# A change to a kernel

A Trainium2 kernel in raw Bass. Each change is traced through the code before it is run; then its result is given, and at the end why.

## The inputs

From the reference program:

~~~python
kernel_name = 'mk_gnn_resnorm_d4_gnn_r8_68a773'
~~~

The reference program's inputs, by name, type and shape:

~~~text
x: float32 [6250, 128]
src: int32 [106250]
dst: int32 [106250]
edge_type_8: int32 [106250]
edge_weight: float32 [106250]
L0_gnn_coef1: float32 [8, 4]
L0_gnn_bases1: float32 [4, 128, 128]
L0_gnn_loopw1: float32 [128, 128]
L0_gnn_bias1: float32 [128]
L0_gnn_coef2: float32 [8, 4]
L0_gnn_bases2: float32 [4, 128, 128]
L0_gnn_loopw2: float32 [128, 128]
L0_gnn_bias2: float32 [128]
L0_gnn_coef3: float32 [8, 4]
L0_gnn_bases3: float32 [4, 128, 128]
L0_gnn_loopw3: float32 [128, 128]
L0_gnn_bias3: float32 [128]
L1_gnn_W: float32 [128, 256]
L1_gnn_b: float32 [128]
L2_gnn_w1: float32 [8, 128, 128]
L2_gnn_sl1: float32 [128, 128]
L2_gnn_b1: float32 [128]
L2_gnn_w2: float32 [8, 128, 128]
L2_gnn_sl2: float32 [128, 128]
L2_gnn_b2: float32 [128]
L3_gnn_W: float32 [128, 256]
L3_gnn_b: float32 [128]
~~~

## The kernel

This version passes the check below. Parts that the changes do not touch are left out, as marked.

~~~python
import concourse.bass as bass
from concourse import mybir
from contextlib import ExitStack
F32 = mybir.dt.float32
BF16 = mybir.dt.bfloat16
I32 = mybir.dt.int32
ALU = mybir.AluOpType
ACT = mybir.ActivationFunctionType
AX = mybir.AxisListType
DVE = mybir.EngineType.DVE
SP = mybir.EngineType.SP
D = 128
N_NODES = 6250
N_EDGES = 106250
N_RELS = 8
N_BASES = 4
WIN = 16
KEYS = WIN * N_RELS
HALF = 8
RING = 2 * HALF
BLOCKS = 8
BLOCK = 104
TILES = BLOCKS * BLOCK
TURNS = TILES // RING
CHUNK = 512
SUB = CHUNK // D
CHUNKS = -(-N_NODES // CHUNK)
NP = CHUNKS * CHUNK
LAST = N_NODES - (CHUNKS - 1) * CHUNK
LAG = 4
PARTS = 3
MAX_PASSES = -(-N_NODES // WIN)
FAR = 100000.0
EPS = 1e-5
BUCKET = 64
BUCKETS = NP // BUCKET
PADS = N_EDGES // D
ROW = D + 2
GROUP = 4
GROUPS = TILES // GROUP
DEEP = 8
ROUNDS = GROUPS // DEEP
SPAN = 2 * BUCKET
TRASH = TILES * D
MAX_SWEEPS = BUCKETS
BLOCK_EDGES = HALF * D
BLOCKS_OF = NP // D
PAD_BUCKET = -(-N_NODES // BUCKET)
NATURAL = KEYS + WIN
THRESHOLDS = NATURAL + D
REL, MEAN = "relational", "mean"
LAYERS = [
    dict(kind=REL, src="x", lin=0, add=("x",), norm=False),
    dict(kind=REL, src="h", lin=1, add=("h",), norm=False),
    dict(kind=REL, src="h", lin=2, add=("h", "x"), norm=True),
    dict(kind=MEAN, mean=0, weighted=True, norm=True),
    dict(kind=REL, src="x", lin=3, add=(), norm=False),
    dict(kind=REL, src="h", lin=4, add=("x",), norm=True),
    dict(kind=MEAN, mean=1, weighted=False, norm=True),
]
REL_BEFORE = [sum(x["kind"] == REL for x in LAYERS[:n]) for n in range(len(LAYERS) + 1)]
MEAN_BEFORE = [sum(x["kind"] == MEAN for x in LAYERS[:n]) for n in range(len(LAYERS) + 1)]
NORM_BEFORE = [sum(x["norm"] for x in LAYERS[:n]) for n in range(len(LAYERS) + 1)]
NORMS = sum(x["norm"] for x in LAYERS)
KEPT_BEFORE = [sum(not x["norm"] for x in LAYERS[:n]) for n in range(len(LAYERS) + 1)]
def chunk_loop(eng, step):
    with eng.Fori(0, CHUNKS // 4) as i:
        for j in range(4):
            step(i * 4 + j, j, i)
    for c in range(CHUNKS // 4 * 4, CHUNKS):
        step(c, c % 4, c // 4)
def edge_passes(eng, P, more, before, turn, opened=None, moved=None):
    with eng.If(more > 0):
        with eng.Fori(0, more) as p:
            if opened:
                opened(p)
            with eng.Fori(0, TURNS) as i:
                turn(i, eng.snap(P * (before * TURNS) + p * TURNS + i))
            if moved:
                moved(p)
def edge_chunks(nc, eng, P, more, before, turn, round_end, step, last):
    def rounds(c):
        start = eng.value_load(round_end[0:1, bass.ds(c, 1)], min_val=0, max_val=TURNS)
        end = eng.value_load(round_end[0:1, bass.ds(c + 1, 1)], min_val=0, max_val=TURNS)
        with eng.If(start < end):
            with eng.Fori(0, end - start) as n:
                i = nc.s_assert_within(start + n, min_val=0, max_val=TURNS - 1,
                                       skip_runtime_bounds_check_because="rounds before end, which is TURNS at most")
                turn(i, eng.snap(P * (before * TURNS) + more * TURNS + i))
        return end
# ... lines 91 to 98 left out
def sum_sweeps(eng, left, turn, moved=None):
    with eng.If(left > 0):
        with eng.Fori(0, left) as p:
            with eng.Fori(0, ROUNDS) as i:
                turn(i, eng.snap(p * ROUNDS + i))
            if moved:
                moved(p)
# ... lines 106 to 118 left out
def is_chunk(c):
    return type(c) is not int or 0 <= c < CHUNKS
def cols(c):
    return bass.ds(c * CHUNK, CHUNK)
def build(nc, x, x_cols, src, src_cols, dst, etype, weight_cols, coefs, bases, loops, rel_ws, mean_ws, biases, mean_biases, out):
    with ExitStack() as ctx:
        def sb(name, shape, dt=F32):
            return ctx.enter_context(nc.sbuf_tensor(name, shape, dt))
        def bank(name):
            return ctx.enter_context(nc.psum_tensor(name, [128, 512], F32))
        def sem(name):
            return ctx.enter_context(nc.semaphore(name))
        tables = [nc.dram_tensor(f"h_table{n}", (NP, D), F32, kind="Internal").ap() for n in range(2)]
        sorted_rows = nc.dram_tensor("sorted_rows", (2 * TILES * D + 4 * D, ROW), F32, kind="Internal").ap()
        bucket_flat = nc.dram_tensor("bucket_flat", (TILES * D,), I32, kind="Internal").ap()
        off_flat = nc.dram_tensor("off_flat", (TILES * D,), I32, kind="Internal").ap()
# ... lines 135 to 137 left out
        nodes = {"x": xT, "h": hT}
        edges_i = sb("edges_i", [D, 3, BLOCKS * D], I32)
        dst_i, type_i = (edges_i[0:BLOCK, n, :].rearrange("p (c e) -> p c e", e=D) for n in range(2))
        srcT_i = edges_i[:, 2, 0:TILES + RING]
# ... lines 142 to 148 left out
        posT = sb("posT", [D, TILES])
        pos_i = sb("pos_i", [D, TILES], I32)
        first_window = sb("first_window", [1, TILES], I32)
        window = sb("window", [1, TILES], I32)
        passes = sb("passes", [1, 2], I32)
        round_end = sb("round_end", [1, CHUNKS + 1], I32)
        tile_i = sb("tile_i", [BLOCK, BLOCKS], I32)
        tile_round = sb("tile_round", [BLOCK, BLOCKS])
        chunk_end = sb("chunk_end", [BLOCK, CHUNKS])
        begun = sb("begun", [BLOCK, CHUNKS, BLOCKS])
        begun_last = sb("begun_last", [BLOCK, CHUNKS])
        chunk_round = sb("chunk_round", [CHUNKS, 1])
        span_row = sb("span_row", [1, 2])
        span_i = sb("span_i", [1, 2], I32)
        ident = sb("ident", [128, 128])
        ones = sb("ones", [128, 128])
        iota = sb("iota", [128, THRESHOLDS + BUCKETS])
        eps = sb("eps", [128, 1])
        lane = sb("lane", [128, 1])
        unused_i = sb("unused_i", [128, 4], I32)
        near_lane = sb("near_lane", [128, 1])
        edge_of = sb("edge_of", [128, GROUPS])
        zero = sb("zero", [128, 2 * BLOCKS_OF])
        basis = sb("basis", [D, 3, N_BASES, D])
# ... lines 173 to 184 left out
        ring = sb("ring", [D, DEEP * GROUP * ROW])
        rows_in = ring[:, 0:RING * D].rearrange("p (s d) -> p s d", d=D)
# ... lines 187 to 197 left out
        bucket_of = edges_i[0:BUCKETS, 0:2, 0:BLOCK_EDGES // 2]
        bucket_hot = ring[0:BUCKETS, RING * D:RING * D + BLOCK_EDGES]
        ranked = ring[0:BUCKETS, RING * D + BLOCK_EDGES:RING * D + 2 * BLOCK_EDGES]
        run = sb("run", [D, BLOCK_EDGES])
        before = run[:, 0:HALF * BUCKETS].rearrange("p (s b) -> p s b", b=BUCKETS)
# ... lines 203 to 235 left out
        SUM = [bank("sum0"), bank("sum1")]
        MSG = [bank("msg0"), bank("msg1")]
        LIN = [bank("lin0"), bank("lin1")]
        IOTA = bank("iota_ps")
        AGG = bank("agg")
        COUNTED = LIN[0]
        consts_set = sem("consts_set")
        src_in, dst_in, type_in, wgt_in = sem("src_in"), sem("dst_in"), sem("type_in"), sem("wgt_in")
        weights_in, late_weights_in = sem("weights_in"), sem("late_weights_in")
        dve_step = sem("dve_step")
        src_cast, key_set, low_set = sem("src_cast"), sem("key_set"), sem("low_set")
        turned_in = sem("turned_in")
        tables_set = sem("tables_set")
        row_read = sem("row_read")
        passes_set = sem("passes_set")
        gathered = [sem(f"gathered{s}") for s in range(RING)]
        onehot_ready = [sem(f"onehot_ready{q}") for q in range(4)]
        summed = [sem(f"summed{q}") for q in range(4)]
        evacuated = [sem(f"evacuated{q}") for q in range(4)]
        messaged = [sem(f"messaged{h}") for h in range(2)]
        added = sem("added")
        pass_moved = sem("pass_moved")
        waits_passed = sem("waits_passed")
        window_set = sem("window_set")
        win_in = [sem(f"win_in{q}") for q in range(4)]
        src_flat_in, flats_set, flats_out = sem("src_flat_in"), sem("flats_set"), sem("flats_out")
        bucket_in = [sem(f"bucket_in{h}") for h in range(2)]
        bucket_used = [sem(f"bucket_used{h}") for h in range(2)]
        rank_step, ranked_set, pos_summed, pos_kept = sem("rank_step"), sem("ranked_set"), sem("pos_summed"), sem("pos_kept")
        totals_set, totals_in = sem("totals_set"), sem("totals_in")
# ... lines 266 to 301 left out
        rows_dma = [sem(f"rows_dma{j}") for j in range(2)]
        back_turned, x_kept = sem("back_turned"), sem("x_kept")
        block = ctx.enter_context(nc.Block())
        X_LOADS = ((0, 3), (3, 6), (6, 9), (9, CHUNKS))
        def dma_before(l, j):
            return l * len(range(j, CHUNKS, 2))
        OPENED = 16
        GATHER_PASS = 16 * TURNS
        def count(P, p, layers_before, i):
            return P * (layers_before * TURNS) + p * TURNS + i
        def apart(eng):
            eng.sem_inc(waits_passed, 1)
        def store(eng, l, c, j):
            eng.wait_ge(rows_ready, c + (l * CHUNKS + 5))
            if l < len(LAYERS) - 1:
                eng.dma_start(tables[l % 2][cols(c), :].rearrange("(k p) d -> p k d", p=D),
                              rows[:, j, :, :]).then_inc(rows_dma[j], 16)
            elif type(c) is int and c == CHUNKS - 1:
                eng.dma_start(out[c * CHUNK:N_NODES, :], rows[0:LAST, j, 0, :]).then_inc(rows_dma[j], 16)
            else:
                eng.dma_start(out[cols(c), :].rearrange("(k p) d -> p k d", p=D),
                              rows[:, j, :, :]).then_inc(rows_dma[j], 16)
        @block.sync
        def _(sp):
            block_of = "(c p e) -> p c e"
            sp.dma_start(dst_i, dst.rearrange(block_of, p=BLOCK, e=D)).then_inc(dst_in, 16)
            sp.dma_start(srcT_i, src_cols).then_inc(src_in, 16)
            sp.dma_start(type_i, etype.rearrange(block_of, p=BLOCK, e=D)).then_inc(type_in, 16)
            for n, (c, c_end) in enumerate(X_LOADS):
                sp.dma_start(xT[:, c * CHUNK:c_end * CHUNK], x_cols[:, c * CHUNK:c_end * CHUNK]).then_inc(x_in[n], 16)
            sp.wait_ge(key_set, 1)
            sp.dma_start(bucket_i, src[0:TILES * D].rearrange(block_of, p=BLOCK, e=D)).then_inc(src_flat_in, 16)
            sp.wait_ge(flats_set, 2)
            sp.dma_start(off_flat.rearrange(block_of, p=BLOCK, e=D), off_i).then_inc(flats_out, 16)
            sp.dma_start(bucket_flat.rearrange(block_of, p=BLOCK, e=D), bucket_i).then_inc(flats_out, 16)
            sp.wait_ge(flats_out, 32)
            def load_flat(row, to, landed, h, first):
                sp.dma_start(to[:, h, :], row[bass.ds(first * D, to.shape[2])].partition_broadcast(to.shape[0]))\
                  .then_inc(landed[h], 16)
            with sp.Fori(0, 2 * TURNS) as n:
                for h in range(2):
                    sp.wait_ge(bucket_used[h], n + 1)
                    load_flat(bucket_flat, bucket_of, bucket_in, h, n * HALF + HALF // 2 * h)
            for h in range(2):
                sp.wait_ge(bucket_used[h], 2 * TURNS + 1)
            P = sp.value_load(passes[0:1, 0:1], min_val=1, max_val=MAX_PASSES)
            l = [x["kind"] for x in LAYERS].index(MEAN)
            for j in range(2):
                sp.wait_ge(rows_dma[j], 16 * dma_before(l, j) + 16)
            with sp.Fori(0, P) as p:
                sp.wait_ge(window_set, p + 1)
                apart(sp)
                with sp.Fori(0, TURNS) as i:
                    k = sp.snap(count(P, p, 0, i))
                    for h in range(2):
                        sp.wait_ge(near_ready[h], k + 1)
                        load_flat(off_flat, near_off, off_in, h, i * RING + HALF * h)
                        _, starts = nc.values_load_multi_w_load_instructions(
                            window[0:1, bass.ds(i * RING + HALF * h, HALF)], engines=[SP], min_val=0,
                            max_val=NP - WIN,
                            skip_runtime_bounds_check_because="starts are destinations, held to NP - WIN on the chip")
                        for s in range(HALF):
                            q = 2 * h + s // 4
                            if s % 4 == 0:
                                sp.wait_ge(expanded[q], k + 1)
                            sp.dma_start(win_rows[:, HALF * h + s, :],
                                         tables[(l - 1) % 2][bass.ds(starts[s], WIN), :]).then_inc(win_in[q], 16)
            sp.wait_ge(all_scattered, P + 1)
            apart(sp)
            sp.wait_ge(groups_set, 1)
            sweeps = sp.value_load(sweeps_i[0:1, 0:1], min_val=1, max_val=MAX_SWEEPS)
            with sp.Fori(0, sweeps) as p:
                n = sp.snap(p * GROUPS)
                for i in range(ROUNDS):
                    for g in range(DEEP):
                        G = DEEP * i + g
                        sp.wait_ge(grouped, n + (G + 1))
                        sp.dma_start(group_in[:, g, :, :].rearrange("p k c -> p (k c)"),
                                     sorted_rows[G * GROUP * D:(G + 1) * GROUP * D, :].rearrange("(p k) c -> p (k c)", k=GROUP))\
                          .then_inc(group_landed[g], 16)
            for j in range(2):
                sp.wait_ge(rows_dma[j], 16 * dma_before(len(LAYERS), j) + 16)
        @block.gpsimd
        def _(pool):
            nc.gpsimd.memset(ident[:, :], 0.0).then_inc(consts_set, 1)
            nc.gpsimd.memset(ones[:, :], 1.0).then_inc(consts_set, 1)
            nc.gpsimd.memset(eps[:, :], EPS).then_inc(consts_set, 1)
            nc.gpsimd.iota(iota[:, 0:KEYS].rearrange("p (r v) -> p r v", v=WIN), [[1, N_RELS], [N_RELS, WIN]],
                           base=0, channel_multiplier=0, allow_small_or_imprecise_dtypes=True).then_inc(consts_set, 1)
            nc.gpsimd.iota(iota[:, KEYS:KEYS + WIN], [[1, WIN]], base=0, channel_multiplier=0,
# ... lines 392 to 410 left out
            pool.wait_ge(src_in, 16)
            pool.wait_ge(passes_set, 1)
            P = pool.value_load(passes[0:1, 0:1], min_val=1, max_val=MAX_PASSES)
            more = pool.value_load(passes[0:1, 1:2], min_val=0, max_val=MAX_PASSES - 1)
            for l, layer in enumerate(LAYERS):
                r, m = REL_BEFORE[l], MEAN_BEFORE[l]
                if layer["kind"] == MEAN:
                    if m == 0:
# ... lines 419 to 421 left out
                        for q in range(4):
                            nc.gpsimd.indirect_dma_start(
                                out=sorted_rows, out_offset=bass.IndirectOffsetOnAxis(ap=unused_i[:, q:q + 1], axis=0),
                                in_=iota[:, 0:ROW], in_offset=None).then_inc(scattered[q], 16)
                        with pool.Fori(0, P) as p:
                            pool.wait_ge(place_set, p + 1)
                            apart(pool)
                            k = pool.snap(count(P, p, 0, 0))
                            for i in range(TURNS):
                                for q in range(4):
# ... lines 432 to 434 left out
                                    for s in range(4 * q, 4 * q + 4):
                                        t = RING * i + s
                                        nc.gpsimd.indirect_dma_start(
                                            out=sorted_rows, out_offset=bass.IndirectOffsetOnAxis(ap=pos_i[:, t:t + 1], axis=0),
                                            in_=scat[:, s, :], in_offset=None).then_inc(scattered[q], 16)
                            for q in range(4):
                                pool.wait_ge(scattered[q], p * (64 * TURNS) + (64 * TURNS + OPENED))
# ... lines 442 to 444 left out
                        with pool.Fori(0, sweeps) as p:
                            n = pool.snap(p * ROUNDS)
                            for i in range(ROUNDS):
                                for g in range(DEEP):
                                    G = DEEP * i + g
# ... lines 450 to 457 left out
                    for j in range(2):
                        pool.wait_ge(rows_dma[j], 16 * dma_before(l, j) + 16)
                    with pool.Fori(0, sweeps) as p:
                        n = pool.snap(sweeps * GROUPS + p * GROUPS)
                        for i in range(ROUNDS):
                            for g in range(DEEP):
                                G = DEEP * i + g
# ... lines 465 to 472 left out
                    continue
                rows_of = x if l == 0 else tables[(l - 1) % 2]
                if l:
                    for j in range(2):
                        pool.wait_ge(rows_dma[j], 16 * dma_before(l, j) + 16)
                with pool.Fori(0, P) as p:
                    pool.sem_inc(pass_opened, 1)
                    k = pool.snap(count(P, p, r, 0))
                    for i in range(TURNS):
                        for h in range(2):
                            pool.wait_ge(summed[2 * h + 1], k + (i + 1))
                            apart(pool)
                            for s in range(HALF * h, HALF * (h + 1)):
                                nc.gpsimd.indirect_dma_start(
                                    out=rows_in[:, s, :], out_offset=None, in_=rows_of[:, :],
                                    in_offset=bass.IndirectOffsetOnAxis(ap=srcT_i[:, i * RING + s:i * RING + s + 1], axis=0),
                                ).then_inc(gathered[s], 16)
                    with pool.If(p < more):
                        pool.wait_ge(summed[3], count(P, p, r, TURNS) + 1)
                        apart(pool)
                        for h in range(2):
                            pool.inc_swdge_sem(gathered[HALF * h:HALF * (h + 1)], [GATHER_PASS] * HALF, mode="sub")
        @block.scalar
        def _(act):
            act.sem_inc(evacuated[2], 1)
# ... lines 498 to 510 left out
            act.wait_ge(src_in, 16)
            act.activation(srcT[:, :], srcT_i, ACT.Copy).then_inc(src_cast, 1)
            for n, (tile, banks) in enumerate(((keyT, SUM), (offT, MSG))):
                for b in range(2):
# ... lines 515 to 525 left out
            def keep_x(stage, c, bank):
                act.wait_ge(back_turned, c + (stage * CHUNKS + 5))
                act.activation(xT[:, cols(c)], bank[:, :], ACT.Copy).then_inc(x_kept, 1)
            def start_acc(layer, c, j):
                act.wait_ge(acc_lin, c + (REL_BEFORE[LAYERS.index(layer)] * CHUNKS + 1))
                act.activation(acc[:, cols(c)], LIN[j % 2][:, :], ACT.Identity,
                               bias=bias[:, layer["lin"]:layer["lin"] + 1]).then_inc(acc_set, 1)
            act.wait_ge(passes_set, 1)
            act.wait_ge(round_ends_set, 1)
            P = act.value_load(passes[0:1, 0:1], min_val=1, max_val=MAX_PASSES)
            more = act.value_load(passes[0:1, 1:2], min_val=0, max_val=MAX_PASSES - 1)
            for l, layer in enumerate(LAYERS):
                rel = layer["kind"] == REL
                r = REL_BEFORE[l]
                if rel:
                    chunk_loop(act, lambda c, j, n: start_acc(layer, c, j))
                    def keep_pos(i):
                        act.wait_ge(pos_summed, i + (r * TURNS + 2))
                        act.activation(posT[:, bass.ds(i * HALF + r * (TURNS * HALF), HALF)], AGG[:, 0:HALF], ACT.Copy)\
                           .then_inc(pos_kept, 1)
                    def evacuate_ranking(i, k):
                        evacuate(i, k)
                        keep_pos(i)
                    def evacuate(i, k):
                        for h in range(2):
                            act.wait_ge(messaged[h], k + 1)
                            for q in (2 * h, 2 * h + 1):
                                act.wait_ge(summed[q], k + 1 + q % 2)
                                act.activation(
                                    sums[:, h, :, 4 * (q % 2):4 * (q % 2) + 4, :].rearrange("p r t v -> p t r v"),
                                    SUM[q % 2][:, :].rearrange("p (t r v) -> p t r v", t=4, v=WIN),
                                    ACT.Copy).then_inc(evacuated[q], 1)
                else:
                    m = MEAN_BEFORE[l]
                    def keep_own(c, n):
                        act.wait_ge(own_turned, n + (c + 1))
                        act.activation(hT[:, cols(c)], SUM[c % 2][:, :], ACT.Copy).then_inc(own_kept, 1)
                    def tags(k, i):
                        for q in range(4):
                            four = bass.ds(i * RING + 4 * q, 4)
                            act.wait_ge(scattered[q], k * 64 + OPENED)
                            act.activation(scat[:, 4 * q:4 * q + 4, D], srcT[:, four], ACT.Copy)
                            act.activation(scat[:, 4 * q:4 * q + 4, D + 1], dstT[:, four], ACT.Copy).then_inc(tagged[q], 1)
                    if m == 0:
                        act.wait_ge(lows_in, 2)
                        with act.Fori(0, P) as p:
                            for c in range(CHUNKS):
                                keep_own(c, p * CHUNKS)
                                with act.Fori(0, TURNS // CHUNKS) as u:
                                    i = u + TURNS // CHUNKS * c
                                    tags(act.snap(count(P, p, 0, i)), i)
                    else:
                        for c in range(CHUNKS):
                            keep_own(c, P * CHUNKS)
                def buffer_free(c, j, n):
                    act.wait_ge(rows_dma[j], n * 16 + (16 * dma_before(l, j) + 16))
                if not layer["norm"]:
                    def rows_out(c, j, n, end):
                        if is_chunk(c - 1):
                            act.wait_ge(turned, c + (l * CHUNKS + 2))
                            buffer_free(c - 1, 1 - j, n if j else n - 1)
                            act.activation(rows[:, 1 - j, :, :].rearrange("p k d -> p (k d)"), LIN[1 - j][:, :],
                                           ACT.Copy).then_inc(rows_ready, 1)
                        if is_chunk(c - 2):
                            store(act, l, c - 2, j)
# ... lines 591 to 595 left out
                def deviate(c, j):
                    act.wait_ge(var_ready, c + (n_norm * CHUNKS + 1))
                    act.activation(std[:, j, :], mv[:, j, :, 1], ACT.Sqrt, bias=eps[:, 0:1]).then_inc(std_ready, 1)
                def norm_step(c, j, n, end):
                    if is_chunk(c - 2):
                        deviate(c - 2, j)
                    if is_chunk(c - 3):
                        store(act, l, c - 3, 1 - j)
                        if not last_layer:
                            keep_x(n_norm, c - 3, AGG)
# ... lines 606 to 612 left out
        def _(pe):
# ... lines 614 to 626 left out
            def turn_table(tile, banks):
                for b in range(2):
                    for c in range(4):
                        last = nc.tensor.transpose(banks[b][:, c * BLOCK:(c + 1) * BLOCK], tile[:, 4 * b + c, :],
                                                   ident[0:BLOCK, 0:BLOCK])
                    last.then_inc(turned_in, 1)
# ... lines 633 to 640 left out
            turn_table(type_f, SUM)
            pe.wait_ge(passes_set, 1)
            turn_table(dst_f, MSG)
            pe.wait_ge(weights_in, 16 * 4)
            nc.tensor.matmul(AGG[:, 0:3 * N_RELS * N_BASES], ones[0:1, :], coef_row[:, :],
                             start=True, stop=True).then_inc(turned_in, 1)
            def back(layer, c, j):
                n = NORM_BEFORE[LAYERS.index(layer)]
                pe.wait_ge(rows_ready, c + (LAYERS.index(layer) * CHUNKS + 5))
                pe.wait_ge(x_kept, c + (n * CHUNKS + 2))
                for s in range(SUB):
                    last = nc.tensor.transpose(AGG[:, s * D:(s + 1) * D], rows[:, j, s, :], ident[:, :])
                last.then_inc(back_turned, 1)
            def own(layer, c, j):
                r = REL_BEFORE[LAYERS.index(layer)]
                pe.wait_ge(acc_set, c + (r * CHUNKS + 1))
                nc.tensor.matmul(LIN[j % 2][:, :], loop_w[:, layer["lin"], :],
                                 nodes[layer["src"]][:, cols(c)], start=True, stop=True).then_inc(acc_lin, 1)
            pe.wait_ge(round_ends_found, 1)
            pe.wait_ge(tables_set, 5)
# ... lines 661 to 666 left out
            P = pe.value_load(passes[0:1, 0:1], min_val=1, max_val=MAX_PASSES)
            more = pe.value_load(passes[0:1, 1:2], min_val=0, max_val=MAX_PASSES - 1)
            for l, layer in enumerate(LAYERS):
                rel = layer["kind"] == REL
                r = REL_BEFORE[l]
                if rel:
# ... lines 673 to 690 left out
                    if layer["lin"] < 3:
                        W = mix_w
                        pe.wait_ge(part, layer["lin"] + 1)
                    else:
                        W = rel_w[:, layer["lin"] - 3, :, :]
# ... lines 696 to 702 left out
                    def opened(p):
                        pe.wait_ge(pass_opened, P * r + p + 1)
                        apart(pe)
                    def sum_pos(i):
                        pe.wait_ge(ranked_set, i + (r * TURNS + 1))
                        pe.wait_ge(pos_kept, i + (r * TURNS + 1))
                        for t in range(HALF):
                            last = nc.tensor.matmul(AGG[:, t:t + 1], ranked[:, t * D:(t + 1) * D], ones[0:BUCKETS, 0:1],
                                                    start=True, stop=True)
                        last.then_inc(pos_summed, 1)
                    def messages_ranking(i, k):
                        messages(i, k)
                        sum_pos(i)
                    def messages(i, k):
                        for h in range(2):
                            for q in (2 * h, 2 * h + 1):
                                pe.wait_ge(onehot_ready[q], k + 1)
                                pe.wait_ge(evacuated[(q + 2) % 4], k + 1)
                                for t in range(4):
                                    pe.wait_ge(gathered[4 * q + t], i * 16 + (GATHER_PASS * r + 16))
                                    last = nc.tensor.matmul(SUM[q % 2][:, t * KEYS:(t + 1) * KEYS], rows_in[:, 4 * q + t, :],
                                                            onehot[:, 4 * q + t, :], start=True, stop=True)
                                last.then_inc(summed[q], 1)
                            for q in (2 * h, 2 * h + 1):
                                pe.wait_ge(evacuated[q], k + 1 + h)
                            pe.wait_ge(added, k * RING + HALF * h + HALF)
                            for n in range(N_RELS):
                                last = nc.tensor.matmul(MSG[h][:, 0:HALF * WIN], W[:, n, :],
                                                        sums[:, h, n, :, :].rearrange("p t v -> p (t v)"),
                                                        start=(n == 0), stop=(n == N_RELS - 1))
                            last.then_inc(messaged[h], 1)
                else:
                    pe.wait_ge(x_kept, 2 + CHUNKS * NORM_BEFORE[l])
                    m = MEAN_BEFORE[l]
                    def own_rows(c, n):
                        pe.wait_ge(own_kept, n + (c + 1))
                        apart(pe)
                        rows_of = SUM[c % 2]
                        nc.tensor.matmul(rows_of[:, :].rearrange("p (s d) -> p s d", d=D), ones_bf[:, :],
                                         bias_parts[:, m * D:(m + 1) * D].unsqueeze(1).broadcast_to([PARTS, SUB, D]),
                                         start=True, stop=False)
                        for s in range(SUB):
                            at = c * CHUNK + s * D
                            last = nc.tensor.matmul(rows_of[:, s * D:(s + 1) * D], xT[:, at:at + D], mean_wT[:, m, 0, :],
                                                    start=False, stop=(s == SUB - 1))
                        last.then_inc(own_turned, 1)
# ... lines 749 to 806 left out
                def mix_sums(c, j):
                    pe.wait_ge(agg_ready, m * CHUNKS + c + 1)
                    pe.wait_ge(rows_ready, c + (l * CHUNKS + 3))
                    for s in range(SUB):
                        at = c * CHUNK + s * D
                        last = nc.tensor.matmul(LIN[j][:, s * D:(s + 1) * D], acc[:, at:at + D], mean_wT[:, m, 1, :],
                                                start=True, stop=True)
                    last.then_inc(turned, 1)
                def turn(c, j):
                    pe.wait_ge(y_ready, c + (r * CHUNKS + 1))
                    pe.wait_ge(rows_ready, c + (l * CHUNKS + 3))
                    for s in range(SUB):
                        last = nc.tensor.transpose(LIN[j][:, s * D:(s + 1) * D], y[:, j, s * D:(s + 1) * D], ident[:, :])
                    last.then_inc(turned, 1)
                def rel_step(c, j, n, end):
                    if is_chunk(c - 1):
                        turn(c - 1, 1 - j)
                    if layer["norm"] and is_chunk(c - 3):
                        back(layer, c - 3, 1 - j)
                def mean_step(c, j, end):
                    if is_chunk(c - 1):
                        mix_sums(c - 1, 1 - j)
                    if l < len(LAYERS) - 1 and is_chunk(c - 3):
                        back(layer, c - 3, 1 - j)
# ... lines 831 to 839 left out
        def _(dve):
            steps_done = [0]
            def link(ins):
                steps_done[0] += 1
                ins.then_inc(dve_step, 1)
                dve.wait_ge(dve_step, steps_done[0])
# ... lines 846 to 876 left out
            nc.vector.tensor_scalar(passes[:, :], span_i[:, :], WIN.bit_length() - 1, None,
                                    ALU.logical_shift_right).then_inc(passes_set, 1)
            dve.wait_ge(type_in, 16)
            link(nc.vector.tensor_copy(type_f[:, :, :], type_i[:, :, :]))
# ... lines 881 to 895 left out
            dve.wait_ge(round_ends_set, 1)
            dve.wait_ge(passes_set, 1)
            dve.wait_ge(row_read, 1)
            dve.wait_ge(src_cast, 1)
            dve.wait_ge(lanes_set, 5)
            P = dve.value_load(passes[0:1, 0:1], min_val=1, max_val=MAX_PASSES)
            more = dve.value_load(passes[0:1, 1:2], min_val=0, max_val=MAX_PASSES - 1)
            for l, layer in enumerate(LAYERS):
# ... lines 904 to 971 left out
                def onehots(h, i, k):
                    dve.wait_ge(summed[2 * h + 1], k + 1)
                    each = [D, 4, KEYS]
                    for q in (2 * h, 2 * h + 1):
                        nc.vector.tensor_tensor(onehot[:, 4 * q:4 * q + 4, :], IOTA[:, 0:KEYS].unsqueeze(1).broadcast_to(each),
                                                keyT[:, bass.ds(i * RING + 4 * q, 4)].unsqueeze(2).broadcast_to(each),
                                                ALU.is_equal).then_inc(onehot_ready[q], 1)
                def adds(h, i, k):
                    _, starts = nc.values_load_multi_w_load_instructions(
                        window[0:1, bass.ds(i * RING + HALF * h, HALF)], engines=[DVE], min_val=0, max_val=NP - WIN,
                        skip_runtime_bounds_check_because="starts are destinations, held to NP - WIN on the chip")
                    dve.wait_ge(messaged[h], k + 2)
                    for s in range(HALF):
                        dve.wait_ge(added, k * RING + (RING + HALF * h + s))
                        at = bass.ds(starts[s], WIN)
                        nc.vector.tensor_tensor(acc[:, at], MSG[h][:, s * WIN:(s + 1) * WIN], acc[:, at],
                                                ALU.add).then_inc(added, 1)
# ... lines 989 to 1006 left out
                def rank(i):
                    n = dve.snap(i + r * TURNS)
                    half = BLOCK_EDGES // 2
                    for h in range(2):
                        dve.wait_ge(bucket_in[h], n * 16 + 16)
                        nc.vector.tensor_scalar(bucket_hot[:, h * half:(h + 1) * half], bucket_of[:, h, :], lane[0:BUCKETS, 0:1],
                                                None, ALU.is_equal).then_inc(bucket_used[h], 1)
                    for h in range(2):
                        dve.wait_ge(bucket_used[h], n + 2)
                        dve.wait_ge(rank_step, n * 2 + (h + 1))
                        hot = bucket_hot[:, h * half:(h + 1) * half]
# ... lines 1018 to 1026 left out
                def settle(i):
                    each = [D, HALF, BUCKETS]
                    for h in range(2):
# ... lines 1030 to 1039 left out
                        nc.vector.scalar_tensor_tensor(posT[:, at], starts_of[:, HALF * h:HALF * (h + 1)], -1.0, posT[:, at],
                                                       ALU.add, ALU.add).then_inc(settle_step, 1)
                def sources():
                    for c in range(BLOCKS):
                        ins = nc.vector.tensor_scalar(since[0:BLOCK, c * BLOCK:(c + 1) * BLOCK], ident[0:BLOCK, 0:BLOCK],
# ... lines 1045 to 1070 left out
                def nears(h, k):
                    dve.wait_ge(off_in[h], k * 16 + 16)
                    dve.wait_ge(expanded[2 * h + 1], k + 1)
                    nc.vector.tensor_scalar(nearT[:, h, :], near_off[:, h, :], near_lane[0:WIN, 0:1], None,
                                            ALU.is_equal).then_inc(near_ready[h], 1)
# ... lines 1076 to 1091 left out
                def scales(h, i, k):
                    for q in (2 * h, 2 * h + 1):
                        dve.wait_ge(expanded[q], k + 2)
                        dve.wait_ge(scattered[q], k * 64 + OPENED)
                        nc.vector.tensor_tensor(scat[:, 4 * q:4 * q + 4, 0:D], MSG[q % 2][:, :].rearrange("p (t d) -> p t d", d=D),
                                                wgtT[:, bass.ds(i * RING + 4 * q, 4)].unsqueeze(2).broadcast_to([D, 4, D]),
                                                ALU.mult).then_inc(scaled[q], 1)
# ... lines 1099 to 1119 left out
                def sweep_end(p, m):
                    nc.vector.tensor_scalar(groups_at[:, :], groups_at[:, :], float(SPAN), float(NP - SPAN),
                                            ALU.add, ALU.min).then_inc(sweep_moved, 1)
                    nc.vector.tensor_scalar(IOTA[:, NATURAL:NATURAL + D], IOTA[:, NATURAL:NATURAL + D], float(SPAN), None,
                                            ALU.add).then_inc(sweep_moved, 1)
                    dve.wait_ge(sweep_moved, left * (2 * m) + p * 2 + 2)
                    apart(dve)
                if rel:
                    def opened(p):
                        onehots(0, 0, dve.snap(count(P, p, r, 0)))
                        dve.wait_ge(acc_set, 2 + CHUNKS * (r + 1))
                    def turn(i, k):
                        onehots(1, i, k)
                        adds(0, i, k)
                        with dve.If(i < TURNS - 1):
                            onehots(0, nc.s_assert_within(i + 1, min_val=1, max_val=TURNS - 1,
                                                          skip_runtime_bounds_check_because="the condition above"), k + 1)
                        adds(1, i, k)
                    def moved(p):
                        nc.vector.tensor_scalar(window[:, :], window[:, :], float(WIN), float(NP - WIN),
                                                ALU.add, ALU.min).then_inc(pass_moved, 1)
                        nc.vector.tensor_scalar(IOTA[:, 0:KEYS], IOTA[:, 0:KEYS], float(KEYS), None, ALU.add)\
                          .then_inc(pass_moved, 1)
                        dve.wait_ge(pass_moved, more * (2 * r) + p * 2 + 2)
                        apart(dve)
                else:
                    m = MEAN_BEFORE[l]
                    if m == 0:
# ... lines 1148 to 1157 left out
                        for j in range(2):
                            dve.wait_ge(rows_dma[j], 16 * dma_before(l, j) + 16)
                        with dve.Fori(0, P) as p:
                            dve.wait_ge(all_scattered, p + 1)
# ... lines 1162 to 1175 left out
                            dve.wait_ge(place_step, p * 6 + 6)
                            dve.wait_ge(expanded[3], count(P, p, 0, TURNS - 1) + 2)
                            nc.vector.tensor_scalar(window[:, :], window[:, :], float(WIN), float(NP - WIN),
                                                    ALU.add, ALU.min).then_inc(window_set, 1)
# ... lines 1180 to 1202 left out
                def columns(c, j, end):
                    dve.wait_ge(added, P * (r * TILES) + more * TILES + end * RING + RING)
                    dve.wait_ge(turned, c + (l * CHUNKS + 1))
                    if not layer["norm"] and not (type(c) is int and c < 2):
# ... lines 1207 to 1218 left out
                def keep(c, j):
                    dve.wait_ge(y_ready, c + (r * CHUNKS + 1))
                    apart(dve)
                    nc.vector.tensor_copy(hT[:, cols(c)], y[:, j, :]).then_inc(y_kept, 1)
                def moments(c, j):
                    dve.wait_ge(turned, c + (l * CHUNKS + 3))
                    for s in range(SUB):
                        ins = nc.vector.bn_stats(stats[:, j, s, :], LIN[j][:, s * D:(s + 1) * D])
                    ins.then_inc(stats_done, 1)
                def variances(c, j):
                    dve.wait_ge(stats_done, c + (n_norm * CHUNKS + 1))
                    apart(dve)
                    for s in range(SUB):
                        ins = nc.vector.bn_aggr(mv[:, j, s, :], stats[:, j, s, :])
                    ins.then_inc(var_ready, 1)
                def normalise(c, j, n):
                    dve.wait_ge(std_ready, c + (n_norm * CHUNKS + 1))
                    nc.vector.reciprocal(rstd[:, j, :], std[:, j, :]).then_inc(rstd_done, 1)
                    dve.wait_ge(rows_dma[j], n * 16 + (16 * dma_before(l, j) + 16))
                    dve.wait_ge(back_turned, n_norm * CHUNKS + 4 if l == len(LAYERS) - 1 else c + (n_norm * CHUNKS + 3))
                    dve.wait_ge(rstd_done, c + (n_norm * CHUNKS + 1))
                    for s in range(SUB):
                        new = (LIN[j] if rel else y[:, j, :])[:, s * D:(s + 1) * D]
                        ins = nc.vector.tensor_scalar(rows[:, j, s, :], new, mv[:, j, s, 0:1],
                                                      rstd[:, j, s:s + 1], ALU.subtract, ALU.mult)
                    ins.then_inc(rows_ready, 1)
                def rel_step(c, j, n, end):
                    if is_chunk(c):
                        columns(c, j, end)
                    if not layer["norm"]:
                        if is_chunk(c - 1):
                            keep(c - 1, 1 - j)
                        return
                    if is_chunk(c - 1):
                        moments(c - 1, 1 - j)
                        variances(c - 1, 1 - j)
                    if is_chunk(c - 2):
                        normalise(c - 2, j, n - 1)
                def mean_step(c, j, end):
                    if is_chunk(c):
                        dve.wait_ge(group_added, sweeps * (m * GROUPS) + left * GROUPS + end * DEEP + DEEP)
                        dve.sem_inc(agg_ready, 1)
                    if is_chunk(c - 1):
                        combine(c - 1, 1 - j)
                        variances(c - 1, 1 - j)
                    if is_chunk(c - 2):
                        normalise(c - 2, j, (c - 2) // 2)
                if rel:
                    def turn_ranking(i, k):
                        onehots(1, i, k)
                        rank(i)
                        adds(0, i, k)
                        with dve.If(i < TURNS - 1):
                            onehots(0, nc.s_assert_within(i + 1, min_val=1, max_val=TURNS - 1,
                                                          skip_runtime_bounds_check_because="the condition above"), k + 1)
                        adds(1, i, k)
                    def turn_settling(i, k):
                        turn(i, k)
                        settle(i)
# ... lines 1278 to 1286 left out
def kernel(x, src, dst, edge_type_8, edge_weight,
# ... lines 1288 to 1297 left out
    def padded(edges, value):
        return _np.concatenate([edges, _np.full(TILES * D - N_EDGES, value, edges.dtype)])
    def by_tile(edges):
        return edges.reshape(-1, D).T
    sources = padded(_np.asarray(src), 0)
    sources = _np.concatenate([sources, sources[0:RING * D]])
# ... lines 1304 to 1321 left out
    operands = [nc.dram_tensor(name, array.shape, _mybir.dt.from_np(array.dtype), kind="ExternalInput").ap()
                for name, array in arrays.items()]
    out = nc.dram_tensor("out_0_dram", (N_NODES, D), _mybir.dt.float32, kind="ExternalOutput").ap()
# ... lines 1325 to 1328 left out
~~~

## The check

Each version is built for the chip and then run in the instruction-level simulator with its race detector on. The run must end, and the outputs must be finite and agree with the reference within bounds. A version can fail by a data race, a semaphore race, a deadlock, NaN or inf, wrong values, a read of memory that it has not written, or a refusal by the build. The simulator fills memory that was never written with NaN and refuses most reads of bytes that still belong to an earlier tile. The race detector takes semaphore waits and drains, with what follows from them, as order. Queue order serves between TensorE's matmuls and transposes, except in the row-tile case below; on another engine it does not order a compute instruction's write after an earlier compute instruction's read, whatever the distance. It also counts as data races, when nothing orders them, two engines on one PSUM bank and 32-partition quadrant, reads included; two matmuls from different row tiles of one tiling mode into one bank and quadrant; and two Pool instructions in which different Q7 cores both read or both write the same 16 partitions, the cores being counted from each operand's start partition. A wait on an engine's compute instruction covers its earlier compute instructions. Most reads of SBUF or PSUM bytes last written under another tensor's name are refused, padding included.

## Change 1, to the kernel above

~~~diff
--- before.py
+++ after.py
@@ -18,6 +18,7 @@
 KEYS = WIN * N_RELS
 HALF = 8
 RING = 2 * HALF
+LENT = 16
 BLOCKS = 8
 BLOCK = 104
 TILES = BLOCKS * BLOCK
@@ -160,6 +161,7 @@
         chunk_round = sb("chunk_round", [CHUNKS, 1])
         span_row = sb("span_row", [1, 2])
         span_i = sb("span_i", [1, 2], I32)
+        lent_i = sb("lent_i", [1, 2, LENT], I32)
         ident = sb("ident", [128, 128])
         ones = sb("ones", [128, 128])
         iota = sb("iota", [128, THRESHOLDS + BUCKETS])
@@ -249,6 +251,8 @@
         row_read = sem("row_read")
         passes_set = sem("passes_set")
         gathered = [sem(f"gathered{s}") for s in range(RING)]
+        lent_in = [sem(f"lent_in{h}") for h in range(2)]
+        lent_landed = [sem(f"lent_landed{h}") for h in range(2)]
         onehot_ready = [sem(f"onehot_ready{q}") for q in range(4)]
         summed = [sem(f"summed{q}") for q in range(4)]
         evacuated = [sem(f"evacuated{q}") for q in range(4)]
@@ -329,6 +333,49 @@
             sp.dma_start(type_i, etype.rearrange(block_of, p=BLOCK, e=D)).then_inc(type_in, 16)
             for n, (c, c_end) in enumerate(X_LOADS):
                 sp.dma_start(xT[:, c * CHUNK:c_end * CHUNK], x_cols[:, c * CHUNK:c_end * CHUNK]).then_inc(x_in[n], 16)
+            sp.wait_ge(passes_set, 1)
+            P = sp.value_load(passes[0:1, 0:1], min_val=1, max_val=MAX_PASSES)
+            more = sp.value_load(passes[0:1, 1:2], min_val=0, max_val=MAX_PASSES - 1)
+            def lent_sources(h, i):
+                sp.dma_start(lent_i[:, h, :], src[bass.ds((i * RING + (HALF * h + HALF - 1)) * D + (D - LENT), LENT)]
+                             .rearrange("(o e) -> o e", o=1)).then_inc(lent_in[h], 16)
+            def lent_opened():
+                for h in range(2):
+                    lent_sources(h, 0)
+            def lent_rows(l, i, p):
+                r = REL_BEFORE[l]
+                k = count(P, p, r, i)
+                listed, turns = sp.snap(k * 16 + P * (16 * r) + p * 16 + 16), sp.snap(k + 1)
+                for h in range(2):
+                    sp.wait_ge(lent_in[h], listed)
+                    apart(sp)
+                    sp.wait_ge(summed[2 * h + 1], turns)
+                    apart(sp)
+                    for part_of in range(0, LENT, 8):
+                        _, sources = nc.values_load_multi_w_load_instructions(
+                            lent_i[0:1, h, part_of:part_of + 8], engines=[SP], min_val=0, max_val=N_NODES - 1,
+                            skip_runtime_bounds_check_because="sources are numbers of nodes")
+                        for e in range(8):
+                            sp.dma_start(rows_in[D - LENT + part_of + e:D - LENT + part_of + e + 1, HALF * h + HALF - 1, :],
+                                         (x if l == 0 else tables[(l - 1) % 2])[bass.ds(sources[e], 1), :]).then_inc(lent_landed[h], 16)
+                    lent_sources(h, i + 1)
+            def lent_passes(l):
+                with sp.If(more > 0):
+                    with sp.Fori(0, more) as p:
+                        lent_opened()
+                        with sp.Fori(0, TURNS) as i:
+                            lent_rows(l, i, p)
+            def lent_turns(l):
+                if l:
+                    for j in range(2):
+                        sp.wait_ge(rows_dma[j], 16 * dma_before(l, j) + 16)
+                lent_passes(l)
+                lent_opened()
+                with sp.Fori(0, TURNS) as i:
+                    lent_rows(l, i, more)
+            lent_passes(0)
+            lent_opened()
+            lent_rows(0, 0, more)
             sp.wait_ge(key_set, 1)
             sp.dma_start(bucket_i, src[0:TILES * D].rearrange(block_of, p=BLOCK, e=D)).then_inc(src_flat_in, 16)
             sp.wait_ge(flats_set, 2)
@@ -338,14 +385,25 @@
             def load_flat(row, to, landed, h, first):
                 sp.dma_start(to[:, h, :], row[bass.ds(first * D, to.shape[2])].partition_broadcast(to.shape[0]))\
                   .then_inc(landed[h], 16)
-            with sp.Fori(0, 2 * TURNS) as n:
-                for h in range(2):
-                    sp.wait_ge(bucket_used[h], n + 1)
-                    load_flat(bucket_flat, bucket_of, bucket_in, h, n * HALF + HALF // 2 * h)
+            for l in range(2):
+                if l:
+                    for j in range(2):
+                        sp.wait_ge(rows_dma[j], 16 * dma_before(l, j) + 16)
+                    lent_passes(l)
+                    lent_opened()
+                    lent_rows(l, 0, more)
+                with sp.Fori(0, TURNS) as i:
+                    n = sp.snap(i + l * TURNS)
+                    for h in range(2):
+                        sp.wait_ge(bucket_used[h], n + 1)
+                        load_flat(bucket_flat, bucket_of, bucket_in, h, n * HALF + HALF // 2 * h)
+                    with sp.If(i < TURNS - 1):
+                        lent_rows(l, nc.s_assert_within(i + 1, min_val=1, max_val=TURNS - 1,
+                                                        skip_runtime_bounds_check_because="the condition above"), more)
             for h in range(2):
                 sp.wait_ge(bucket_used[h], 2 * TURNS + 1)
-            P = sp.value_load(passes[0:1, 0:1], min_val=1, max_val=MAX_PASSES)
-            l = [x["kind"] for x in LAYERS].index(MEAN)
+            lent_turns(2)
+            l = MEAN_BEFORE.index(1) - 1
             for j in range(2):
                 sp.wait_ge(rows_dma[j], 16 * dma_before(l, j) + 16)
             with sp.Fori(0, P) as p:
@@ -379,6 +437,8 @@
                         sp.dma_start(group_in[:, g, :, :].rearrange("p k c -> p (k c)"),
                                      sorted_rows[G * GROUP * D:(G + 1) * GROUP * D, :].rearrange("(p k) c -> p (k c)", k=GROUP))\
                           .then_inc(group_landed[g], 16)
+            lent_turns(4)
+            lent_turns(5)
             for j in range(2):
                 sp.wait_ge(rows_dma[j], 16 * dma_before(len(LAYERS), j) + 16)
         @block.gpsimd
@@ -483,9 +543,10 @@
                             pool.wait_ge(summed[2 * h + 1], k + (i + 1))
                             apart(pool)
                             for s in range(HALF * h, HALF * (h + 1)):
+                                held_by = D - LENT if s % HALF == HALF - 1 else D
                                 nc.gpsimd.indirect_dma_start(
-                                    out=rows_in[:, s, :], out_offset=None, in_=rows_of[:, :],
-                                    in_offset=bass.IndirectOffsetOnAxis(ap=srcT_i[:, i * RING + s:i * RING + s + 1], axis=0),
+                                    out=rows_in[0:held_by, s, :], out_offset=None, in_=rows_of[:, :],
+                                    in_offset=bass.IndirectOffsetOnAxis(ap=srcT_i[0:held_by, i * RING + s:i * RING + s + 1], axis=0),
                                 ).then_inc(gathered[s], 16)
                     with pool.If(p < more):
                         pool.wait_ge(summed[3], count(P, p, r, TURNS) + 1)
@@ -571,7 +632,7 @@
                         with act.Fori(0, P) as p:
                             for c in range(CHUNKS):
                                 keep_own(c, p * CHUNKS)
-                                with act.Fori(0, TURNS // CHUNKS) as u:
+                                for u in range(TURNS // CHUNKS):
                                     i = u + TURNS // CHUNKS * c
                                     tags(act.snap(count(P, p, 0, i)), i)
                     else:
@@ -720,6 +781,8 @@
                                 pe.wait_ge(evacuated[(q + 2) % 4], k + 1)
                                 for t in range(4):
                                     pe.wait_ge(gathered[4 * q + t], i * 16 + (GATHER_PASS * r + 16))
+                                    if 4 * q + t in (HALF - 1, RING - 1):
+                                        pe.wait_ge(lent_landed[h], k * (16 * LENT) + 16 * LENT)
                                     last = nc.tensor.matmul(SUM[q % 2][:, t * KEYS:(t + 1) * KEYS], rows_in[:, 4 * q + t, :],
                                                             onehot[:, 4 * q + t, :], start=True, stop=True)
                                 last.then_inc(summed[q], 1)
~~~

### Trace

1. Hunks in order.
   - `LENT = 16`: a constant.
   - `lent_i`: SBUF [1, 2, 16] int32, 128 bytes per partition.
   - `lent_in[h]`, `lent_landed[h]`: four new semaphores.
   - SP: `passes_set` wait and `more` added, `P` moved up, new helpers `lent_sources`, `lent_opened`, `lent_rows`, `lent_passes`, `lent_turns`; layer 0 passes and turn 0 put before `key_set`.
   - SP: the bucket loop split over layers 0 and 1 with `lent_rows` between loads; `lent_turns(2)`; `l` from `MEAN_BEFORE`.
   - SP tail: `lent_turns(4)`, `lent_turns(5)`.
   - Pool: slots 7 and 15 of `rows_in` gather only partitions 0 to 111.
   - Activation: the `u` loop unrolled.
   - PE: a `lent_landed[h]` wait before tiles 7 and 15.

2. Constants. TILES = 832, TURNS = 52, CHUNKS = 13, `TURNS // CHUNKS` = 4. `MEAN_BEFORE` = [0,0,0,0,1,1,1,2], so `MEAN_BEFORE.index(1) - 1` = 3, the first MEAN layer, as before. The unrolled `u` gives `i` = 4c..4c+3 as plain ints, and `count` and `bass.ds` accept them.

3. Are the index loads in bounds? `lent_sources(h, i)` reads from `(i*16 + 8h + 7)*128 + 112`. For i = 52, h = 1 the end is 848*128. `sources = _np.concatenate([sources, sources[0:RING * D]])` gives 832*128 + 16*128 = 848*128 elements. The extra load at i = 52 is inside, provided the elided `arrays` passes this array as `src`; the line lies in the left-out part of `kernel`.

4. Do the right rows go to the right lanes? Column `i*RING + s` of `srcT_i` is tile `i*16 + s` with edge e on partition e. Tile 8h+7, edges 112..127 are what `lent_i` holds. Destination partitions are `112 + part_of + e`, with part_of 0 and 8, so 112..127. Pool covers 0..111. The source table, `x` for l = 0 and otherwise `tables[(l - 1) % 2]`, equals Pool's `rows_of`. All 128 partitions are written.

5. `lent_landed` arithmetic. Each turn and half issues 16 copies of +16, so 256. PE waits for `k*256 + 256`. Only SP increments, and turn k+1's copies start after `summed[2h+1]` reaches k+2, which PE raises after consuming turn k. Full counts only, so no premature pass. The largest wait is 256*260 = 66560 with P = 1; the Trainium skill does not say how high a semaphore counts. The kernel's own `p * (64 * TURNS)` waits would grow with P too.

6. `rows_in` write after read: `sp.wait_ge(summed[2 * h + 1], turns)` with turns = k+1 is the same value as Pool's `summed[2h+1], k + (i+1)`. For layers 1, 2, 4 and 5 SP also takes the `rows_dma` waits, as Pool does. Table reads finish before PE's messages, so before the stores of a later layer overwrite that table.

7. Can SP block the ranking? Layer 0 with more = 0: `lent_rows(0, 0, 0)` needs `lent_in[h]` >= 16, its own load, and `summed` >= 1, the same value Pool takes before its first gather. Then `key_set`, flats, and the loop. At i = 0: `bucket_used` >= 1, flat load 0, then `lent_rows(1)` needs `summed[1]` >= 2, meaning turn 0's matmuls, whose rows were issued already. DVE's `turn_ranking(0)` does `onehots(1, 0)` before `rank(0)`, and `rank(0)`'s load is issued before SP stops. No circle appears in printed lines. At i = 51 the `If` skips. For more > 0 the early passes run before `src_flat_in`; whether DVE's `flats` stands before those passes is in left-out lines.

8. `lent_in` count. Before turn i of pass p in relational layer r, there were rP + p passes of 53 loads (one opening, 52 in turns), then 1 + i. The wait is 16*(52(rP+p) + i) + 16(rP+p) + 16 = 16*(53(rP+p) + i + 1). They agree, so a reader waits for every load issued so far on that half.

9. Who orders one load of `lent_i[:, h, :]` after another? Within a pass, load i+1 is issued after `wait_ge(lent_in[h], listed)` for load i, so those writes are ordered. The register loads of turn i precede the reload on SP's own sequencer, and their values address the row copies issued before it; whether the detector takes that as order is not shown.

10. Pass boundary. Turn 51 ends with `lent_sources(h, i + 1)`, that is i = 52, into `lent_i[:, h, :]`. The next `lent_in` wait is in the next `lent_rows`. Before it comes `lent_opened()`, which issues `lent_sources(h, 0)` into the same 64 bytes. With P = 1: in layer 0, load number 53 (total 848) is issued; SP finishes the loop, waits `rows_dma[j]` for layer 1, then issues load 54. Nothing has waited for `lent_in[h]` = 848; the next wait asks for 864, after both are in flight.

11. Does another line close it? `rows_dma` counts Activation's table stores, whose chain goes through PE, DVE and Activation and never touches `lent_in`. PE waits on `lent_landed` only, and load 53 is issued after turn 51's row copies, so those copies prove nothing about it. `apart(sp)` increments `waits_passed` only. Both DMAs share SP's queue, but the Trainium skill's DMA page says a later descriptor's completion guarantees an earlier one has finished reading, not writing, and tells authors to wait on the completion semaphore. So two writes to `lent_i[:, h, :]` are unordered. It repeats before layers 2, 4 and 5, and between passes if more > 0.

12. Consequence for values: after both land, the late load could leave tile 839's or 847's sources, but in time order the first is long finished at a layer change. Values probably agree; the defect is the missing order.

13. Remaining places. `[1, 16]` int32 copies and one-row DMAs are plain SP transfers. `sweeps` in SP is still loaded after `groups_set`. The trailing i = 52 load after layer 5 has no follower.

14. Forecast: the write-after-write on `lent_i` between the i = 52 load and the next opening load is met on every schedule at the layer 0 to layer 1 boundary, or earlier between passes. A hang through the left-out `flats`, and the counter size, are only possible. The expected result is a data race report.

Verdict before the run: it fails with a data race (chance of passing: 23 in 100).

### Result

The version failed with a data race.

~~~text
RaceCondition: Single-core race (core 0)
WRITE(lent_i) without proper synchronization with prior op WRITE(lent_i) that updates lent_in1 to 3392, but this WRITE only waited on lent_in1 >= 3376. Both are SDMA packets (numbered per (queue, engine) ring, over the whole run, in the order their producers registered them): prior is packets on HWDGE queue of SP (qSPDynamicHW) engines 0 (#8441 on engine 0); current is packets on HWDGE queue of SP (qSPDynamicHW) engines 0 (#8443 on engine 0): same ring (engine 0), but no packet from #8441 up to (not including) #8443 carries DMB or WB, and a bit on the later packet itself orders nothing before  [cut]
Prior Instruction I-3982 :  SP DMACopy out=[dt.int32@lent_i_set+16:[[32, 1], [1, 16]], R64[SP_bcreg0_lo:SP_bcreg0_hi]] in=[dt.int32@in_src_dram_set:R[SP_tmp_3980][[16, 1], [1, 16]], R64[SP_bcreg0_lo:SP_bcreg0_hi]] queue=qSPDynamicHW mode=Copy oob_is_err=True cce_op=AluOpType.bypass single_packet=False ant_dge_precooked=True  update:S[lent_in1]+=16
Current Instruction I-4288 :  SP DMACopy out=[dt.int32@lent_i_set+16:[[32, 1], [1, 16]]] in=[dt.int32@in_src_dram_set+2032:[[16, 1], [1, 16]]] queue=qSPDynamicHW mode=Copy oob_is_err=True cce_op=AluOpType.bypass single_packet=False ant_dge_precooked=True  update:S[lent_in1]+=16
~~~

## Trying a fix

Steps 9 to 11 found it: `lent_in1` at 3392 is 16*212, the end of four passes of 53 loads. The next write, the opening load at +2032, had behind it only the wait for 3376, 16*211. The repair must wait for all 16*53 counts per earlier pass before reopening `lent_i`. The message is cut after the ring note.

~~~diff
--- before.py
+++ after.py
@@ -340,6 +340,8 @@
                 sp.dma_start(lent_i[:, h, :], src[bass.ds((i * RING + (HALF * h + HALF - 1)) * D + (D - LENT), LENT)]
                              .rearrange("(o e) -> o e", o=1)).then_inc(lent_in[h], 16)
-            def lent_opened():
+            def lent_opened(l, p):
+                listed = sp.snap(P * (REL_BEFORE[l] * 16 * (TURNS + 1)) + p * (16 * (TURNS + 1)))
                 for h in range(2):
+                    sp.wait_ge(lent_in[h], listed)
                     lent_sources(h, 0)
             def lent_rows(l, i, p):
@@ -363,5 +365,5 @@
                 with sp.If(more > 0):
                     with sp.Fori(0, more) as p:
-                        lent_opened()
+                        lent_opened(l, p)
                         with sp.Fori(0, TURNS) as i:
                             lent_rows(l, i, p)
@@ -371,9 +373,9 @@
                         sp.wait_ge(rows_dma[j], 16 * dma_before(l, j) + 16)
                 lent_passes(l)
-                lent_opened()
+                lent_opened(l, more)
                 with sp.Fori(0, TURNS) as i:
                     lent_rows(l, i, more)
             lent_passes(0)
-            lent_opened()
+            lent_opened(0, more)
             lent_rows(0, 0, more)
             sp.wait_ge(key_set, 1)
@@ -391,5 +393,5 @@
                         sp.wait_ge(rows_dma[j], 16 * dma_before(l, j) + 16)
                     lent_passes(l)
-                    lent_opened()
+                    lent_opened(l, more)
                     lent_rows(l, 0, more)
                 with sp.Fori(0, TURNS) as i:
~~~

Each opening load now waits for 848 counts per earlier pass on its half, exactly what 53 loads supply, so both kinds of pass boundary are ordered. The first opening waits for 0, and no wait depends on a later load. The remaining risks are one more register value on SP and the untouched `lent_landed` total: with `P` = 1 it reaches 66560 in the last relational layer, which might exceed what a semaphore can hold. Passing is more likely than not. Chance of passing: 66 in 100.

The patched version failed with a semaphore race.

~~~text
SemaphoreRace: The program ends on core 0 but no engine of the core is ordered after these semaphore increments. Wait for each on core 0 before the program ends (a plain Pool drain also waits for Pool's own DMAs):
  semaphore $131 lent_in0: SP (I-4506) (incremented it to 4240)
  semaphore $132 lent_in1: SP (I-4633) (incremented it to 4240)
~~~

### A second try, on top of the first

The first try's cause held: the data race on `lent_i` is gone, and a second fault that it hid now shows. The message names the last increments of `lent_in0` and `lent_in1`, to 4240 each. That is 16*265, five relational layers of 53 loads with `P` = 1. The last load per half comes from `lent_sources(h, i + 1)` at i = 51 in `lent_turns(5)`, which the change added. The opening wait covers earlier passes only, and after layer 5 no pass opens, so nothing waits for those two loads; step 13 took the absence of a follower for harmless. SP's closing lines wait on `rows_dma` alone. `lent_landed` is closed by PE's waits, whose last value is its full total. The repair must wait on both halves for 848 counts per pass over all relational layers. Waiting after `lent_turns(5)` leaves every load and count as it is.

~~~diff
--- before.py
+++ after.py
@@ -442,4 +442,7 @@
             lent_turns(4)
             lent_turns(5)
+            lent_all = sp.snap(P * (REL_BEFORE[-1] * 16 * (TURNS + 1)))
+            for h in range(2):
+                sp.wait_ge(lent_in[h], lent_all)
             for j in range(2):
                 sp.wait_ge(rows_dma[j], 16 * dma_before(len(LAYERS), j) + 16)
~~~

`REL_BEFORE[-1]` is 5, so the new wait asks for 5*848 = 4240 with `P` = 1, the very value in the message. SP issued those loads itself, so the wait cannot deadlock. The run has reached the end of the program, so the `lent_landed` total of 66560 gave no trouble, and only these two semaphores were listed. What remains is the comparison of outputs, should it come after this report; sources and lanes match in the trace. Chance of passing: 91 in 100.

The patched version passed the check.

The pass confirms both waits in the simulator; the patched version was not run on a chip. With `more` = 0 here, as the total of 265 loads shows, the reopening between passes of one layer never ran. The patch cures both faults and keeps the change whole. It gives up the overlap of a pass's unused last load with the next opening. That load at i = 52 could instead be skipped, with every `listed` count changed to match.

## Why change 1 failed

A later descriptor on one ring does not prove that an earlier write has finished. By the Trainium skill's DMA page a wait must prove it: on the load's own full count, or on the strongly ordered increment of a later DMA on every engine that the load used. At the reported boundary neither stood on SP's own queue before the opening load of half 1. Before the change there was no such buffer: Pool took its indices from `srcT_i`, loaded once.

The second fault has its own rule, given by the check: some engine must be ordered after each DMA's semaphore increment before the program ends. A load whose data nobody reads still increments its semaphore.

On a chip the page gives no guarantee for the first fault either. A late stale write would put the i = 52 load's indices in `lent_i`, but a whole layer's tail lies between the two here, so harm is unclear.

The trace in hindsight. Steps 10 and 11 named the right pair of writes, but step 11's "So two writes to `lent_i[:, h, :]` are unordered" was drawn for the layer 0 to layer 1 boundary, where no race was reported; it never looked for a later SP load whose count is waited on. Step 13 saw the trailing load without a follower but missed that its increments need a wait before the end.

Step 14 is false: "met on every schedule at the layer 0 to layer 1 boundary". With P = 1, as the second run's total shows, the report falls between layers 4 and 5. Step 11's "It repeats before layers 2, 4 and 5" is borne out only for 5.

Step 11's "those copies prove nothing about it" likely holds only for half 1. Half 0's last load is issued before turn 51's row copies of half 1, which likely follow it on engine 0 and whose `lent_landed[1]` PE waits on.

The likely reason for the quiet earlier boundaries: in layers 0 and 1 the i = 52 load is issued in trip 50, and trip 51's `load_flat` follows it. The strongly ordered increment of that `load_flat` is probably waited on before the layer ends. Before layer 4, later SP loads likely serve the same way.

The simulator passed with step 5's total of 66560, which does not settle the counter size on a chip. Steps 3 and 7 rested on left-out lines of `kernel` and `flats`.

To carry over. When a loop prefetches one load past its last turn into a reused buffer, check that something waits for that load's full count before the next loop's opening load and before the program ends, and check each boundary for later waited DMAs that may already order it.
